# A change to a kernel

A Trainium2 kernel in Tile. Each change is traced through the code before it is run; then its result is given, and at the end why.

## The inputs

The reference program's inputs, by name, type and shape:

~~~text
x: float32 [6250, 256]
src: int32 [100000]
dst: int32 [100000]
L0_gnn_W: float32 [256, 256]
L0_mix_w_qkv: float32 [768, 256, 5]
L0_mix_bn_gamma: float32 [768]
L0_mix_bn_beta: float32 [768]
L0_mix_w_dw: float32 [768, 1, 5]
L0_mix_w_pw: float32 [768, 32, 1]
L0_mix_w_res: float32 [256, 512, 1]
L0_mix_b_res: float32 [256]
L0_ffn_W_gat: float32 [256, 16]
L0_ffn_att_src: float32 [4, 4]
L0_ffn_att_dst: float32 [4, 4]
L0_ffn_b_gat: float32 [16]
L0_ffn_ln_gamma: float32 [16]
L0_ffn_ln_beta: float32 [16]
L0_ffn_W1: float32 [4, 256, 512]
L0_ffn_b1: float32 [4, 512]
L0_ffn_W2: float32 [4, 512, 256]
L0_ffn_b2: float32 [4, 256]
L0_ffn_edge_index: int32 [2, 131072]
L1_gnn_W: float32 [2, 256, 256]
L1_gnn_b: float32 [2, 256]
L1_gnn_resW: float32 [256, 256]
L1_gnn_resb: float32 [256]
L1_mix_w_qkv: float32 [1536, 256]
L1_mix_w_out: float32 [256, 512]
L1_mix_b_out: float32 [256]
L1_ffn_gamma: float32 [256]
L1_ffn_beta: float32 [256]
L1_ffn_Wr: float32 [256, 8]
L1_ffn_br: float32 [8]
L1_ffn_W1: float32 [8, 256, 512]
L1_ffn_b1: float32 [8, 512]
L1_ffn_W2: float32 [8, 512, 256]
L1_ffn_b2: float32 [8, 256]
~~~

## The kernel

This version passes the check below. Parts that the changes do not touch are left out, as marked.

~~~python
import math
from contextlib import ExitStack, nullcontext
from types import SimpleNamespace
import concourse.bass as bass
import concourse.tile as tile
from concourse import mybir
from concourse._compat import with_exitstack
F32 = mybir.dt.float32
F32R = mybir.dt.float32r
BF16 = mybir.dt.bfloat16
I32 = mybir.dt.int32
U16 = mybir.dt.uint16
# ... lines 13 to 18 left out
PSUM = bass.MemoryType.PSUM
DRAM = bass.MemoryType.DRAM
P = 128
N = 6250
D = 256
NG = 49
NPAD = NG * P
LAST = N - (NG - 1) * P
NB = NG + 1
EPS = 1e-5
# ... lines 29 to 34 left out
MAIN = 788
# ... lines 36 to 38 left out
def chunks(total, size):
    return [(i, min(size, total - i)) for i in range(0, total, size)]
class Env:
    def __init__(self, ctx, tc):
        self.ctx, self.tc, self.nc = ctx, tc, tc.nc
        self.cp = ctx.enter_context(tc.tile_pool(name="consts", bufs=1))
        self.big = ctx.enter_context(tc.tile_pool(name="big", bufs=1))
        self.sp = ctx.enter_context(tc.tile_pool(name="small", bufs=2))
        self.dp = ctx.enter_context(tc.tile_pool(name="dram", bufs=1, space=DRAM))
        nc, cp = self.nc, self.cp
        self.iota = cp.tile([P, P], F32, name="iota")
        nc.gpsimd.iota(self.iota, pattern=[[1, P]], base=0, channel_multiplier=0,
                       allow_small_or_imprecise_dtypes=True)
        part = cp.tile([P, 1], F32, name="part")
        nc.gpsimd.iota(part, pattern=[[0, 1]], base=0, channel_multiplier=1,
                       allow_small_or_imprecise_dtypes=True)
        self.part = part
        self.ident = cp.tile([P, P], F32, name="ident")
        nc.vector.tensor_scalar(self.ident, self.iota, part, None, op0=ALU.is_equal)
        self.step = cp.tile([P, P], F32, name="step")
        nc.vector.tensor_scalar(self.step, self.iota, -1.0, part, op0=ALU.add, op1=ALU.is_equal)
        nc.vector.tensor_tensor(self.step, self.ident, self.step, op=ALU.subtract)
        nc.vector.tensor_scalar(self.step[:, :1], part, P - 1.0, None, op0=ALU.is_equal)
        nc.vector.tensor_scalar(self.step[:1, :1], self.step[:1, :1], 1.0, None, op0=ALU.add)
        nc.vector.tensor_scalar(self.step, self.step, 0.5, None, op0=ALU.mult)
        self.ones = cp.tile([P, P], F32, name="ones")
        nc.vector.memset(self.ones, 1.0)
        self.valid = cp.tile([P, 1], F32, name="valid")
        nc.vector.tensor_scalar(self.valid, part, float(LAST), None, op0=ALU.is_lt)
# ... lines 68 to 78 left out
    def small(self, like, tag):
        shape = list(like.shape)
        t = self.sp.tile([shape[0], math.prod(shape[1:])], F32, tag=tag, name=tag)
        return t if len(shape) == 2 else t.rearrange("p (a b) -> p a b", b=shape[2])
    def rsqrt(self, out, x, bias=0.0, floor=0.0, log=False):
        nc = self.nc
        v, t = self.small(x, "rs_v"), self.small(x, "rs_t")
        nc.vector.tensor_scalar(v, x, bias, floor, op0=ALU.add, op1=ALU.max)
        if log:
            nc.scalar.activation(t, v, AF.Ln)
            nc.scalar.activation(out, t, AF.Exp, scale=-0.5)
        else:
            nc.scalar.activation(t, v, AF.Sqrt)
            nc.vector.reciprocal(out, t)
        nc.vector.tensor_tensor(t, out, out, op=ALU.mult)
        nc.vector.tensor_tensor(t, t, v, op=ALU.mult)
        nc.vector.tensor_scalar(t, t, -0.5, 1.5, op0=ALU.mult, op1=ALU.add)
        nc.vector.tensor_tensor(out, out, t, op=ALU.mult)
# ... lines 97 to 99 left out
        self.rsqrt(out, ss, floor=1e-18, log=True)
        self.nc.vector.tensor_scalar(out, out, ATANH_MAX, 1.0, op0=ALU.mult, op1=ALU.min)
    def stats(self, mv, x, many=False):
# ... lines 103 to 105 left out
    def transpose2(self, out, x, pp, tag="tp", dve=False):
        nc = self.nc
        ps = pp.tile([P, 4, P], F32, tag=tag, bufs=2, name="tp")[:, :2]
# ... lines 109 to 114 left out
class Signs:
    def __init__(self, e, cp):
# ... lines 117 to 119 left out
        nc.vector.tensor_copy(bits[:, 7:], e.part)
# ... lines 121 to 126 left out
        for i, c in enumerate((7, 8, 9, 10, 11, 12, 6)):
            nc.vector.tensor_scalar(self.diag[:, i], e.ident, dq[:, c : c + 1], None, op0=ALU.mult)
        nc.vector.tensor_scalar(self.diag[:, 7], self.diag[:, 6], -1.0, None, op0=ALU.mult)
        nc.vector.tensor_scalar(self.diag[:, 8], e.ident, -1.0, None, op0=ALU.mult)
# ... lines 131 to 133 left out
class Bitonic:
    def __init__(self, e, X, pp, F, streams):
        self.e, self.nc, self.X, self.pp, self.F, self.streams = e, e.nc, X, pp, F, streams
        self.cur = {s: 0 for s in streams}
        self.levels = (F * P - 1).bit_length()
        self.hold = {}
# ... lines 140 to 146 stand in the diff
        return self.X[c], self.X[1 - c]
    def stage(self, s, d, k=None):
        a, o = self.swap(s)
        cols = slice(s[0] * P, s[1] * P)
        if k is None:
# ... lines 152 to 154 left out
        else:
            v = lambda t: t[:, cols].rearrange("p (m e s h d) -> p m e s h d", e=2, h=2, d=d, s=(1 << k) // (2 * d))
            va, vo = v(a), v(o)
            for u in range(2):
                self.minmax(va[:, :, u, :, 0], va[:, :, u, :, 1], vo[:, :, u, :, 0], vo[:, :, u, :, 1], up=u == 1)
    def sign(self, k, b):
# ... lines 161 to 167 left out
        return self.e.signs.diag[:, 8] if flip else self.e.ident
# ... lines 169 to 171 left out
            ps = self.pp.tile([P, 512], F32, tag="srt", bufs=2, name="srt_ps")
# ... lines 173 to 185 left out
        for ps, b0, n in self.hold[s]:
# ... lines 187 to 190 left out
    def first_wide(self, d):
        c = self.cur[self.streams[0]]
        a, t = self.X[c], self.X[1 - c]
        D, nb = d // P, self.F // P
        at = {b0 + i: ps[:, i * P : (i + 1) * P] for s in self.streams for ps, b0, n in self.hold[s] for i in range(n)}
# ... lines 196 to 203 left out
    def wide(self, d):
        for s in self.streams:
            a, o = self.swap(s)
        F = self.F
        at = F // (2 * d) * 2 * d
# ... lines 209 to 218 left out
    def work(self, run=0):
        w, S = [], self.streams
        stages = lambda s, top: [lambda c=c: self.stage(s, 1 << c) for c in range(top, -1, -1)]
        for s in S:
            w += [lambda k=k, c=c, s=s: self.stage(s, 1 << c, k) for k in range(1, 7) for c in range(k - 1, -1, -1)]
            w += stages(s, 6) + [lambda s=s: self.turn(s, 8)]
        for k in range(8, self.levels + 1):
            top = k - 8
            if top > 6:
                w.append(lambda top=top: self.first_wide(1 << top))
                w += [lambda c=c: self.wide(1 << c) for c in range(top - 1, 6, -1)]
            end = run.bit_length() - 1 if run and k == self.levels else 0
            for s in S:
                if top > 6:
                    w += stages(s, 6)[: 7 - end]
                else:
                    w += [lambda s=s, top=top: self.first(s, 1 << top)] + stages(s, top - 1)
                if run and k == self.levels:
                    continue
                w.append(lambda s=s: self.turn(s))
            if run and k == self.levels:
                break
            for s in S:
                w += [lambda s=s: self.first(s, 64)] + stages(s, 5)
# ... lines 243 to 250 stand in the diff
    def __init__(self, e, name, n_edges, run=1):
        self.e, self.name, self.n, self.run = e, name, n_edges, run
        self.C = (n_edges + P - 1) // P
        self.T = self.C + NG * run
        assert self.C % max(run, 1) == 0
# ... lines 256 to 260 left out
    def load_edges(self, t, ap, fill, most):
        nc, C = self.e.nc, self.C
        full, rest = self.n // C, self.n % C
# ... lines 264 to 267 left out
        if rest:
            nc.sync.dma_start(t[full : full + 1, :rest], ap[full * C :].rearrange("(o c) -> o c", o=1))
        nc.vector.tensor_scalar(t, t, float(most), None, op0=ALU.min)
    def prepare(self, wp, key_ap, other_ap, n_act=0):
        e, C, nc = self.e, self.C, self.e.nc
        X = self.X
        key = X[1].bitcast(I32)[:, :C]
        self.load_edges(key, key_ap, N, N)
        lane = X[0].bitcast(I32)[:, :C]
        nc.vector.tensor_scalar(lane, key, P - 1, None, op0=ALU.bitwise_and)
        lg = wp.tile([P, 2, C], BF16, tag=f"{self.name}_lg", name="s_lg")
        self.lanef, self.grp = lg[:, 0], lg[:, 1]
        self.lanes(lane, n_act)
        code = X[0].bitcast(I32)[:, :C]
        nc.vector.scalar_tensor_tensor(code, key, 2.0, lane, op0=ALU.mult, op1=ALU.subtract)
        nc.vector.tensor_scalar(key, key, 7, None, op0=ALU.arith_shift_right)
        nc.vector.tensor_copy(self.grp, key)
        nc.vector.tensor_scalar(code, code, 13, None, op0=ALU.logical_shift_left)
        oth = key
        self.load_edges(oth, other_ap, 0, N - 1)
        nc.vector.tensor_tensor(code, code, oth, op=ALU.bitwise_or)
    def lanes(self, lane, n_act):
        nc, C = self.e.nc, self.C
        n_act = n_act // 8 * 8 if n_act < C else C
# ... lines 292 to 295 left out
    def count(self, wp, pp, deg, n_act=0):
        e, C, nc = self.e, self.C, self.e.nc
        n_act = n_act // 8 * 8 if n_act < C else C
        ps = [pp.tile([P, NG], F32, tag="srt", bufs=2, name=f"deg_ps{i}") if m else None
              for i, m in enumerate((n_act, C - n_act))]
        iota8 = wp.tile([P, P if n_act < C else NG, 8], BF16, tag="iota8", name="iota8")
        nc.vector.tensor_copy(iota8, e.iota[:, : iota8.shape[1], None].to_broadcast(list(iota8.shape)))
        def mm(ps, l, og, c0, c):
            nc.tensor.matmul(ps, l, og[:, :, c], start=(c0 + c in (0, n_act)), stop=(c0 + c in (n_act - 1, C - 1)))
        self.begin_pairs(pp)
        def step(c0, n, act):
            og = wp.tile([P, NG, 8], BF16, tag="og", bufs=2, name="og")
            nc.vector.tensor_tensor(og[:, :, :n], iota8[:, :NG, :n],
                                    self.grp[:, None, c0 : c0 + n].to_broadcast([P, NG, n]), op=ALU.is_equal)
            self.count_pairs(wp, iota8, og, c0, n)
            if act:
                for c in range(n):
                    if c % 4 == 0:
                        ol = wp.tile([P, 4, P], BF16, tag="ola", bufs=2, name="ol")
                    nc.scalar.activation(ol[:, c % 4], e.iota, AF.Sign, bias=self.lanef[:, c0 + c : c0 + c + 1])
                    mm(ps[0], ol[:, c % 4], og, c0, c)
            else:
                ol = wp.tile([P, P, 8], BF16, tag="s_t", bufs=2, name="ol")
                nc.vector.tensor_tensor(ol[:, :, :n], iota8[:, :, :n],
                                        self.lanef[:, None, c0 : c0 + n].to_broadcast([P, P, n]), op=ALU.is_equal)
                for c in range(n):
                    mm(ps[1], ol[:, :, c], og, c0, c)
        def total():
            self.end_pairs(wp)
            if n_act < C:
                nc.vector.tensor_copy(deg, ps[1])
            if n_act:
                s = wp.tile([P, NG], F32, tag="runs", name="runs")
                nc.vector.tensor_copy(s, ps[0])
                d = pp.tile([P, NG], F32, tag="srt", bufs=2, name="runs_ps")
                nc.tensor.matmul(d, e.step, s, start=True, stop=True)
                if n_act < C:
                    nc.vector.tensor_tensor(deg, deg, d, op=ALU.add)
                else:
                    nc.vector.tensor_copy(deg, d)
        act, dve = chunks(n_act, 8), chunks(C - n_act, 8)
        w = [lambda c=c: step(*c, True) for c in act]
        more = [lambda c=c: step(n_act + c[0], c[1], False) for c in dve]
        at = len(more) / (len(w) + 1)
        mixed, j = [], 0
        for i, x in enumerate(w):
            while j < (i + 1) * at - 1:
                mixed.append(more[j])
# ... lines 344 to 360 stand in the diff
        need = wp.tile([P, 2, NG], F32, tag="need", name="need")
        nc.vector.tensor_copy(need[:, 0], need_i)
        n = wp.tile([P, 1], F32, tag="tiles_n", name="tiles_n")
        nc.vector.tensor_tensor(need[:, 1], need[:, 0], ps, op=ALU.add)
# ... lines 365 to 367 left out
        for r in range(self.run):
            nc.vector.tensor_scalar(need[:, 1], need[:, 0], -float(r * P), e.part, op0=ALU.add, op1=ALU.is_gt)
            at = wp.tile([P, NG], F32, tag="pad_at", name="pad_at")
            nc.vector.tensor_scalar(at, e.iota[:, :NG], 256.0, -256.0 * NG, op0=ALU.mult, op1=ALU.add)
            nc.vector.tensor_tensor(at, at, need[:, 1], op=ALU.mult)
            pad = X[:, C + r * NG : C + (r + 1) * NG]
            nc.vector.tensor_scalar(pad, at, 256.0 * NG + 128, None, op0=ALU.add)
            nc.vector.tensor_scalar(pad, pad, 13, N, op0=ALU.logical_shift_left, op1=ALU.bitwise_or)
        if F > T:
            nc.vector.memset(X[:, T:], (NG << 21) | (128 << 13) | N)
        self.fill(wp, (NG << 21) | (128 << 13) | N)
        self.mark()
    def fill(self, wp, code):
        nc, C = self.e.nc, self.C
        if self.n < C * P:
            full, rest = self.n // C, self.n % C
            last = wp.tile([1, C - rest], I32, tag="s_last", name="s_last")
            nc.vector.memset(last, code)
            nc.sync.dma_start(self.X[0].bitcast(I32)[full : full + 1, rest:C], last)
    def mark(self):
        X = self.X[0].bitcast(I32)
        self.e.nc.vector.tensor_tensor(X, X, self.e.signs.mark.to_broadcast([P, self.F]), op=ALU.bitwise_or)
# ... lines 390 to 399 stand in the diff
    def sort(self, pp):
        self.net = Bitonic(self.e, self.X, pp, self.F, self.streams)
        return self.net.work(self.run)
    def finish(self, wp):
        c = self.net.cur[self.streams[0]]
        self.decode(wp, self.X[c], self.X[1 - c])
# ... lines 406 to 414 left out
    def save_rows(self):
        X = self.X[self.net.cur[self.streams[0]]].bitcast(I32)
# ... lines 417 to 422 left out
    def part(self, t0, t1):
        p = Tiles.__new__(Tiles)
        p.e, p.T, p.run = self.e, t1 - t0, self.run
        p.gidx, p.dl, p.gts = self.gidx[:, t0:t1], self.dl[:, t0:t1], self.gts[:, t0:t1]
        return p
    def groups(self, t, engines=(DVE,)):
        n = min(REGS, self.T - t)
        _, regs = self.e.nc.values_load_multi_w_load_instructions(
# ... lines 431 to 433 left out
def blend(*works):
    return [w for _, w in sorted((((i + 0.5) / len(x), w) for x in works for i, w in enumerate(x)), key=lambda x: x[0])]
# ... lines 436 to 449 left out
class Halves(Sorted):
    LOW = 4
    HIGH_TILES = 592
    LOW_TILES = 320
    FIRST = 48
    def __init__(self, e, name, n_edges):
# ... lines 456 to 462 left out
        self.last = cp.tile([1, self.bins[1]], I32, name=f"{name}_last")
# ... lines 464 to 468 left out
    def temp(self, wp, shape, dt=I32):
        return wp.tile(shape, dt, tag="s_t", bufs=2, name="s_t")
    def prepare(self, wp, key_ap, other_ap, n_act=0):
        nc, C = self.e.nc, self.C
# ... lines 473 to 476 left out
        self.lanef, self.grp, self.sgrp = (lg[:, i, :C] for i in range(3))
# ... lines 478 to 497 left out
        self.pairs_ps = pp.tile([self.LOW, NG], F32, tag="srt", bufs=2, name="pairs_ps")
# ... lines 499 to 503 left out
        nc, C = self.e.nc, self.C
# ... lines 505 to 511 left out
    def pads(self, wp, pp, deg):
        e, C, F, nc, L = self.e, self.C, self.F, self.e.nc, self.LOW
        H, B = self.bins[0], sum(self.bins)
        ps = pp.tile([P, 512], F32, tag="srt", bufs=2, name="cnt_ps")
        nc.tensor.matmul(ps[:, :NG], e.ones, deg, start=True, stop=True)
        ps2 = pp.tile([P, 512], F32, tag="srt", bufs=2, name="cnt2_ps")
# ... lines 518 to 522 left out
        ni = wp.tile([P, B], I32, tag="ola", bufs=2, name="bins_i")
# ... lines 524 to 551 left out
        nc.vector.tensor_scalar(pad, pad, 14, N, op0=ALU.logical_shift_left, op1=ALU.bitwise_or)
# ... lines 553 to 575 left out
        nc.vector.tensor_scalar(o, o, float(self.FIRST), 255.0, op0=ALU.is_ge, op1=ALU.mult)
# ... lines 577 to 579 left out
        nc.vector.tensor_scalar(K, K, float(N), None, op0=ALU.min)
# ... lines 581 to 585 left out
    def rest(self, wp):
        return Tiles(self.e, wp, self.kept, self.kept_g, f"{self.name}_r", self.HIGH_TILES, self.T - self.HIGH_TILES)
    def more(self, i):
        return self.e.nc.values_load(self.n_tiles[:, i : i + 1], min_val=0, max_val=self.F,
                                     skip_runtime_bounds_check_because="the sort has as many tiles")
class Pairs:
    def __init__(self, srt):
        self.e, self.srt = srt.e, srt
# ... lines 594 to 598 left out
    def begin(self, wp):
        nc, e = self.e.nc, self.e
        self.iota = wp.tile([P, P, 8], BF16, name="pair_iota")
# ... lines 602 to 604 left out
    def build(self, wp, pp, tag, t0, T, keep):
        nc, srt = self.e.nc, self.srt
# ... lines 607 to 635 left out
    def sums(self, wp, pp, tag, table, acc):
        nc, L, srt = self.e.nc, self.srt.LOW, self.srt
        s = SimpleNamespace()
        def step(g):
            if g == 0:
                s.ps = [pp.tile([P, L, P], F32, tag=tag, bufs=2, name="pair_sum") for _ in range(2)]
            if g * L % REGS == 0:
                n = min(REGS, srt.bins[1] - g * L)
                _, s.regs = nc.values_load_multi_w_load_instructions(
                    srt.last[0:1, g * L : g * L + n], engines=[SP], min_val=0, max_val=srt.F,
                    skip_runtime_bounds_check_because="it is a tile, or the one after the last")
            x = wp.tile([P, D], F32, tag="pair_x", bufs=3, name="pair_x")
            nc.sync.dma_start(x, by_group(table, g, 1)[:, 0])
            m = wp.tile([P, L, P], F32, tag="pair_m", bufs=3, name="pair_m")
            for i in range(L):
                nc.sync.dma_start(m[:, i], self.blocks[bass.ds(s.regs[(g * L + i) % REGS] * P, P)])
            for k in range(2):
                nc.tensor.matmul(s.ps[k], x[:, k * P : (k + 1) * P], m, start=(g == 0), stop=(g == NG - 1))
        def end():
            for k in range(2):
# ... lines 656 to 658 left out
                for i in range(L):
                    nc.tensor.transpose(ps[:, i], o[:, i], self.e.ident)
                v = acc[:, :L, k * P : (k + 1) * P]
                nc.vector.tensor_tensor(v, v, ps, op=ALU.add)
        return [(lambda g=g: step(g), 2.6) for g in range(NG)] + [(end, 2.0)]
class Interleave:
    def __init__(self, work, steps, tc=None, ahead=0):
        self.tc, self.ahead = tc, ahead
        self.work = [w if isinstance(w, tuple) else (w, 1.0) for w in work]
        self.per = sum(w for _, w in self.work) / max(steps, 1)
        self.goal = self.done = 0.0
# ... lines 670 to 675 stand in the diff
                f()
            self.done += w
            self.at += 1
    def finish(self):
        while self.at < len(self.work):
            with self.tc.high_priority(offset=self.ahead) if self.ahead else nullcontext():
                self.work[self.at][0]()
            self.at += 1
def aggregate(e, srt, wp, pp, table, acc, works=(), bufs=8, ahead=1500, lag=0, early=0):
    nc = e.nc
    il = [Interleave(list(w), srt.T - early, e.tc, first) for w, first in works]
    split = table.shape[1] == 2 * D
    dt = F32R if split else F32
    regs, done = None, []
    for t in range(srt.T):
        with e.tc.high_priority(offset=ahead):
            if t % REGS == 0:
                regs = srt.groups(t)
            r = wp.tile([P, 2 if split else 1, D], dt, tag="rows", bufs=bufs, name="rows")
            nc.gpsimd.indirect_dma_start(
                out=r.bitcast(F32).rearrange("p a d -> p (a d)"), out_offset=None, in_=table[:],
                in_offset=bass.IndirectOffsetOnAxis(ap=srt.gidx[:, t : t + 1], axis=0))
# ... lines 698 to 702 left out
            first, last = t % srt.run == 0, t % srt.run == srt.run - 1
            i = t // srt.run % 2
            if first and i == 0:
                ps = pp.tile([P, 2, D], F32, tag="agg", bufs=2, name="agg")
            for k in range(r.shape[1]):
                mm = nc.tensor.matmul(ps[:, i], s[:, t % 4], r[:, k], start=first and k == 0,
# ... lines 709 to 719 left out
def layernorm_terms(e, name):
    mv = e.cp.tile([P, NG, 2], F32, tag="ln_mv", name=f"{name}_mv")
# ... lines 722 to 736 left out
        nc.vector.tensor_tensor(t["lo"], t["lo"], t["z2"], op=ALU.mult)
        nc.vector.tensor_scalar(t["lo"], t["lo"], 1.0 / (2 * k + 1), None, op0=ALU.add)
# ... lines 739 to 745 left out
    nc.vector.scalar_tensor_tensor(t["hi"], t["hi"], 0.5, t["b"], op0=ALU.mult, op1=ALU.mult)
# ... lines 747 to 750 left out
    nc.vector.tensor_tensor(f, f, t["hi"], op=ALU.mult)
def by_group(ap, g0, n):
    return ap[g0 * P : (g0 + n) * P].rearrange("(g l) d -> l g d", l=P)
def load_nodes(e, out, ap, g0, n):
# ... lines 755 to 758 left out
    if g0 + n == NG:
        nc.vector.memset(out[:, n - 1], 0.0)
        nc.sync.dma_start(out[:LAST, n - 1], ap[(NG - 1) * P :])
class Mix0:
    def __init__(self, e, wp, pp, hT, a):
        self.e, self.wp, self.pp, self.hT = e, wp, pp, hT
        nc = e.nc
        self.wq = wp.tile([P, 2, 768], F32, name="m_wq")
        nc.sync.dma_start(self.wq, a["m_wqkvT"].rearrange("(k p) o -> p k o", p=P))
        self.gb = wp.tile([P, 3, 6], F32, name="m_gb")
        nc.sync.dma_start(self.gb, a["m_chan"].rearrange("t (b p) -> p t b", p=P))
# ... lines 770 to 775 left out
        for b in range(6):
            nc.scalar.activation(self.pw[:, b], self.pw[:, b], AF.Copy, scale=self.gb[:, 2, b : b + 1])
        self.scale = wp.tile([P, 6], F32, name="m_scale")
        self.bias = wp.tile([P, 6], F32, name="m_bias")
# ... lines 780 to 824 stand in the diff
        nc.vector.tensor_tensor(self.bias, self.gb[:, 1], self.bias, op=ALU.subtract)
    def work(self):
        stages = []
        for g0, n in chunks(NG, 2):
            s = SimpleNamespace(g0=g0, n=n)
            first = [(lambda s=s: self.start(s), 0.0)]
            first += [(lambda s=s, b=b: self.channels(s, b), 0.5 * n) for b in range(6)]
            first += [(lambda s=s, i=i, x=x: self.rows(s, i, x), 1.0) for i in range(n) for x in (1, 0, 2)]
            second = [(lambda s=s: self.factors(s), 1.0)] + [(lambda s=s, i=i: self.ratio(s, i), 1.0) for i in range(n)]
            for i in range(n):
                second += [(lambda s=s, i=i: self.divide(s, i), 1.0), (lambda s=s, i=i: self.norm(s, i), 0.5)]
            second.append((lambda s=s: self.clip(s), 0.5))
            third = [(lambda s=s, i=i: self.project(s, i), 2.5) for i in range(n)]
            stages.append((first, second, third))
        w = []
        for c in range(len(stages) + 1):
            parts = [stages[c][0] if c < len(stages) else [], stages[c - 1][1] + stages[c - 1][2] if c else []]
            total = [sum(x[1] for x in p) or 1.0 for p in parts]
            at, done = [0, 0], [0.0, 0.0]
            while at[0] < len(parts[0]) or at[1] < len(parts[1]):
                k = min((k for k in range(2) if at[k] < len(parts[k])), key=lambda k: done[k] / total[k])
                w.append(parts[k][at[k]])
                done[k] += parts[k][at[k]][1]
                at[k] += 1
        return w
    def start(self, s):
        wp = self.wp
# ... lines 852 to 855 left out
    def channels(self, s, b):
        nc, g0, m, w = self.e.nc, s.g0, s.n, s.n * P
        ps = self.pp.tile([P, 512], F32, tag="mm", bufs=1, name="m_ps")
        for k in range(2):
            nc.tensor.matmul(ps[:, :w], self.wq[:, k, b * P : (b + 1) * P], self.hT[:, g0 : g0 + m, k, :],
                             start=(k == 0), stop=(k == 1))
        nc.scalar.activation(s.t[:, b, :w], ps[:, :w], AF.Relu, bias=self.bias[:, b : b + 1],
                             scale=self.scale[:, b : b + 1])
    def rows(self, s, i, j):
        nc, wp, t = self.e.nc, self.wp, s.t
# ... lines 866 to 886 left out
        e, nc, wp, n = self.e, self.e.nc, self.wp, s.n
# ... lines 888 to 902 left out
        d = self.wp.tile([P, D], F32, tag="m_d", bufs=1, name="m_d")
        nc.scalar.activation(d, y[:, D:], AF.Identity, scale=inv, bias=self.one)
        nc.scalar.activation(y, y, AF.Abs, scale=inv, bias=self.one)
        nc.scalar.activation(y, y, AF.Ln)
        nc.scalar.activation(y, y, AF.Exp, scale=-1.0)
# ... lines 908 to 925 left out
        e, nc, wp = self.e, self.e.nc, self.wp
        ps = self.pp.tile([P, 4, P], F32, tag="mo", bufs=1, name="m_oT_ps")
# ... lines 928 to 931 left out
        ps = self.pp.tile([P, 512], F32, tag="mo", bufs=1, name="m_ps")
# ... lines 933 to 939 left out
    def finish(self, c4):
        e, nc = self.e, self.e.nc
        rn = self.wp.tile([P, NG], F32, name="m_rn")
        e.rsqrt(rn, self.ss, floor=1e-30)
        nc.vector.tensor_tensor(c4, self.ss, rn, op=ALU.mult)
        nc.scalar.activation(c4, c4, AF.Tanh)
        nc.vector.tensor_scalar(c4, c4, MAXN, None, op0=ALU.min)
        nc.vector.tensor_tensor(c4, c4, rn, op=ALU.mult)
def layer0_first(e, a, srts, router, pairs):
    nc = e.nc
    s_src, s_dst, s_gat = srts
    deg_s = e.cp.tile([P, NG], F32, name="deg_s")
    deg_g = e.cp.tile([P, NG], F32, name="deg_g")
    c4 = e.cp.tile([P, NG], F32, name="c4")
    acc = e.slot("A", (NB, D), "acc0")
    hT = e.slot("B", (NG, 2, P), "hT")
    table = e.dp.tile([NPAD, D], F32, name="table0")
    mv, rs, nb = layernorm_terms(e, "ln0")
    with e.tc.tile_pool(name="p0", bufs=1) as wp, e.tc.tile_pool(name="p0_ps", bufs=1, space=PSUM) as pp:
        e.signs = Signs(e, wp)
        f = wp.tile([P, NG], F32, name="log_f")
        tscale = wp.tile([P, NG], F32, name="tscale")
        s_src.space(wp)
# ... lines 963 to 969 stand in the diff
                load_nodes(e, acc[:, g0 : g0 + n], a["x"], g0, n)
# ... lines 971 to 979 stand in the diff
            ss = w0.tile([P, NG], F32, name="xn_ss")
            nc.vector.tensor_tensor(ss, rs, rs, op=ALU.mult)
            nc.vector.scalar_tensor_tensor(ss, mv[:, :, 1], float(D), ss, op0=ALU.mult, op1=ALU.mult)
# ... lines 983 to 1003 stand in the diff
                if g % 4 == 3 or g == NG - 1:
                    g0, n = g // 4 * 4, g % 4 + 1
                    nc.sync.dma_start(by_group(table, g0, n), acc[:, g0 : g0 + n])
            net.finish()
            s_src.finish(wp)
        with e.tc.tile_pool(name="p1", bufs=1, reuse_waits="tile") as w1:
            mix.wp = w1
            gat = s_gat.all_work(w1, pp, a["edges"][1], a["edges"][0], deg_g) + [lambda: router.places(w1, pp, deg_g)]
            ft = hT.rearrange("p g k n -> p g (k n)")
            def residual(g0, n):
                x = w1.tile([P, 4, D], F32, tag="m_vv", bufs=2, name="x_in")
                load_nodes(e, x[:, :n], a["x"], g0, n)
# ... lines 1016 to 1027 stand in the diff
def top2_gates(e, wp, gates, s, before, n, E, rank=None):
    nc = e.nc
    gt = wp.tile([P, n, E, E], F32, tag="t2_gt", name="t2_gt")
    eq = wp.tile([P, n, E, E], F32, tag="t2_eq", name="t2_eq")
    other, own = s[:, :, None, :].to_broadcast([P, n, E, E]), s[:, :, :, None].to_broadcast([P, n, E, E])
    nc.vector.tensor_tensor(gt, other, own, op=ALU.is_gt)
    nc.vector.tensor_tensor(eq, other, own, op=ALU.is_equal)
    nc.vector.tensor_tensor(eq, eq, before[:, None].to_broadcast([P, n, E, E]), op=ALU.mult)
# ... lines 1036 to 1041 left out
    nc.vector.tensor_tensor(gates, s, m[:, :, None].to_broadcast([P, n, E]), op=ALU.subtract)
# ... lines 1043 to 1046 left out
    nc.vector.tensor_tensor(gates, gates, m[:, :, None].to_broadcast([P, n, E]), op=ALU.mult)
def before_mask(e, wp, E):
    b = wp.tile([P, E, E], F32, name="before")
    e.nc.gpsimd.iota(b, pattern=[[-1, E], [1, E]], base=0, channel_multiplier=0,
                     allow_small_or_imprecise_dtypes=True)
    e.nc.vector.tensor_scalar(b, b, 0.0, None, op0=ALU.is_lt)
    return b
class Router:
    CH = 80
    def __init__(self, e, srt):
        self.e, self.srt = e, srt
# ... lines 1058 to 1060 left out
        self.table = dram([NPAD, 20], "gat_table")
        self.target = dram([NPAD, 4], "gat_target")
        self.at_first = dram([self.slots + NPAD, 4], "gat_first")
        self.sums = dram([self.slots + 1, 24], "gat_sums")
# ... lines 1065 to 1093 left out
        nc.vector.tensor_scalar(tri, e.iota, e.part, None, op0=ALU.is_gt)
        ps = pp.tile([P, 2, NG], F32, tag="srt", bufs=2, name="gat_ps")
# ... lines 1096 to 1127 left out
        self.before = before_mask(self.e, wp, 4)
    def features(self, pp, yT, g0, n):
        nc = self.e.nc
        ps = pp.tile([P, 7, 24], F32, tag="o", bufs=2, name="gat_h")
# ... lines 1132 to 1172 left out
        r.node = n[:, 2:3]
# ... lines 1174 to 1179 left out
    def work(self, r, wp, last, step):
        e, nc, CH, W = self.e, self.e.nc, self.CH, r.W
        sums = self.sums[r.base : r.base + P * W].rearrange("(q j) c -> q j c", j=W)
# ... lines 1183 to 1185 left out
        for c0, w in chunks(W - sum(x[1] for x in ends), CH) + ends:
# ... lines 1187 to 1233 left out
    def after(self, ld, w):
        self.e.tc.add_manual_dep(ld.ins, w.ins.name,
# ... lines 1236 to 1240 left out
        ps = pp.tile([P, 512], F32, tag="srt", bufs=2, name="gat_uT")
# ... lines 1242 to 1253 left out
                ps = pp.tile([P, 512], F32, tag="srt", bufs=2, name="gat_uT")
# ... lines 1255 to 1268 left out
            ps = pp.tile([P, 2, 20], F32, tag="srt", bufs=2, name="gat_cT")
# ... lines 1270 to 1297 left out
        spread = lambda x: x[:, :, :, None].to_broadcast([P, n, 4, 4])
        over = lambda x: x[:, None, :].to_broadcast([P, n, 16])
        w = [t(4, f"gat_w{i}") for i in range(3)]
        m, den, agg, tmp = t(4, "gat_mx"), t(4, "gat_den"), t(16, "gat_agg"), t(16, "gat_tmp")
# ... lines 1302 to 1317 left out
        nc.vector.tensor_tensor(heads(agg), heads(agg), spread(den), op=ALU.mult)
        nc.vector.tensor_tensor(agg, agg, over(self.ln[:, 0]), op=ALU.add)
        mean, var = t(1, "gat_mean"), t(1, "gat_var")
        one = lambda x: x[:, :, 0]
        wide = lambda x: x.to_broadcast([P, n, 16])
        nc.vector.tensor_reduce(one(mean), agg, axis=AX.X, op=ALU.add)
        nc.vector.tensor_scalar(mean, mean, 1.0 / 16, None, op0=ALU.mult)
        nc.vector.tensor_tensor(agg, agg, wide(mean), op=ALU.subtract)
        nc.vector.tensor_tensor(tmp, agg, agg, op=ALU.mult)
        nc.vector.tensor_reduce(one(var), tmp, axis=AX.X, op=ALU.add)
        nc.vector.tensor_scalar(var, var, 1.0 / 16, None, op0=ALU.mult)
        e.rsqrt(one(mean), one(var), bias=EPS, log=True)
        nc.vector.tensor_tensor(agg, agg, wide(mean), op=ALU.mult)
# ... lines 1331 to 1338 left out
        self.e, self.wp, self.pp, self.E = e, wp, pp, E
        nc = e.nc
        self.w1 = e.slot("A", (2 * E, 512), f"{f}_w1")
        self.w2 = wp.tile([P, 4 * E, D], F32, name=f"{f}_w2")
        w1, w2 = a[f"{f}_W1"].rearrange("(c p) h -> p c h", p=P), a[f"{f}_W2"].rearrange("(c p) o -> p c o", p=P)
# ... lines 1344 to 1351 left out
        e, wp, pp, nc, E = self.e, self.wp, self.pp, self.e.nc, self.E
# ... lines 1353 to 1384 left out
        self.e, self.wp, self.pp, self.yT, self.a = e, wp, pp, yT, a
# ... lines 1386 to 1391 left out
    def work(self):
        w, old = [], None
        for x in range(4):
            w.append((lambda x=x: self.weights(x), 0.0))
            for g0, n in chunks(NG, 2):
                s = SimpleNamespace(x=x, g0=g0, n=n)
                for hb in range(4):
                    w.append((lambda s=s, hb=hb: self.hidden(s, hb), n))
                    if old is not None and hb % 2 and hb // 2 < old.n:
                        w.append((lambda s=old, j=hb // 2: self.result(s, j), 2.0))
                old = s
        return w + [(lambda s=old, j=j: self.result(s, j), 2.0) for j in range(old.n)]
    def weights(self, x):
        nc, wp, a = self.e.nc, self.wp, self.a
        self.w1 = wp.tile([P, 2, 512], F32, tag="f0_w1", bufs=2, name="f0_w1")
# ... lines 1407 to 1428 left out
def layer0_second(ctx, e, a, xs, acc, deg_s, router, s_dst, pairs):
# ... lines 1430 to 1436 left out
    with e.tc.tile_pool(name="p2a", bufs=1) as w0, e.tc.tile_pool(name="p2_ps", bufs=1, space=PSUM) as pp:
        router.weights(wp, a)
        ex = Experts0(e, w0, pp, yT, a)
        before = e.tc.tile_pool(name="p2p", bufs=1)
# ... lines 1441 to 1461 left out
        with e.tc.tile_pool(name="p2b", bufs=1) as w1:
# ... lines 1463 to 1483 left out
    with e.tc.tile_pool(name="p2t", bufs=1) as w0:
        router.two = w0.tile([P, 2, NG, 24], F32, name="gat_two")
        with e.tc.tile_pool(name="p2c", bufs=1) as w1, e.tc.tile_pool(name="p2c_ps", bufs=1, space=PSUM) as pp:
# ... lines 1487 to 1490 left out
        with e.tc.tile_pool(name="p2d", bufs=1, reuse_waits="tile") as w1, e.tc.tile_pool(name="p2d_ps", bufs=1, space=PSUM) as pp:
# ... lines 1492 to 1615 left out
ATT = 36
# ... lines 1617 to 1629 left out
    def work(self, pp, groups, again=False):
        self.pp = pp
        s = [SimpleNamespace(g=g, again=again) for g in groups]
        stages = (lambda s: self.features(s, 0), lambda s: self.features(s, 1), self.normalize, self.products)
        return staged([tuple(lambda s=s, f=f: f(s) for f in stages) for s in s], (2.2, 2.2, 1.0, 1.2))
# ... lines 1635 to 1887 left out
def layer1_first(ctx, e, a, s_dst, conv):
    nc, acc = e.nc, conv.acc
    accf = acc.rearrange("p g d -> p (g d)")
    with ExitStack() as inner:
# ... lines 1892 to 1896 left out
        with e.tc.tile_pool(name="l1r", bufs=1) as w2:
# ... lines 1898 to 1904 left out
        att = Attend1(e, mid.enter_context(e.tc.tile_pool(name="att", bufs=1, reuse_waits="tile")), conv, a)
        with e.tc.tile_pool(name="l1b", bufs=1) as w2, e.tc.tile_pool(name="l1b_ps", bufs=1, space=PSUM) as p2:
# ... lines 1907 to 1918 left out
        with e.tc.tile_pool(name="l1q", bufs=1) as w2:
            with e.tc.If(many > s_dst.HIGH_TILES):
                aggregate(e, s_dst.rest(w2), w2, conv.pp, conv.tables[1], accf, bufs=6)
        with e.tc.tile_pool(name="l1d", bufs=1) as w2, e.tc.tile_pool(name="l1d_ps", bufs=1, space=PSUM) as p2:
# ... lines 1923 to 1930 left out
        with (e.tc.tile_pool(name="l1e", bufs=1, reuse_waits="tile") as w2,
# ... lines 1932 to 2031 left out
~~~

## The check

Each version is built for the chip and then run in the instruction-level simulator with its race detector on. The run must end, and the outputs must be finite and agree with the reference within bounds. A version can fail by a data race, a semaphore race, a deadlock, NaN or inf, wrong values, a read of memory that it has not written, or a refusal by the build. The simulator fills memory that was never written with NaN and refuses most reads of bytes that still belong to an earlier tile. Tile gives a tile its slot at its first write; tiles of one tag take their slots in the order in which the code first writes them, while other ready work may be reordered; a deadlock over slots is found when the kernel is built.

## Change 1, to the kernel above

~~~diff
--- before.py
+++ after.py
@@ -140,7 +140,7 @@
     def minmax(self, lo, hi, olo, ohi, up=True):
         nc = self.nc
         nc.vector.tensor_tensor(olo, lo, hi, op=ALU.min if up else ALU.max)
-        nc.vector.tensor_tensor(ohi, lo, hi, op=ALU.max if up else ALU.min)
+        self.last = nc.vector.tensor_tensor(ohi, lo, hi, op=ALU.max if up else ALU.min)
     def swap(self, s):
         c = self.cur[s]
         self.cur[s] = 1 - c
@@ -243,8 +243,14 @@
                 w.append(lambda s=s, k=k: self.turn(s, k + 1 if k < self.levels else None))
         return w
 ACTN = 60
-ACT0 = 32
+ACT0 = 75
+STEPS = 4
+WAIT = 30.0
+CNT = 2.0
+NODES = 74
+AHEAD = 0
 EARLY1 = 80
+LAG1 = 0
 EARLY4 = 30
 class Sorted:
     MAIN = 848
@@ -344,17 +350,67 @@
                 j += 1
             mixed.append(x)
         return mixed + more[j:] + [total]
+    def bins_first(self, wp, pp, room, n_act):
+        e, C, nc = self.e, self.C, self.e.nc
+        self.iota8 = wp.tile([P, NG, 8], BF16, name="iota8")
+        nc.vector.tensor_copy(self.iota8, e.iota[:, :NG, None].to_broadcast([P, NG, 8]))
+        ones = wp.tile([P, P], BF16, name="ones_b")
+        nc.vector.memset(ones, 1.0)
+        room = room.bitcast(BF16)
+        at = room.shape[1] // (8 * NG)
+        room = room[:, : at * 8 * NG].rearrange("p (c g j) -> p c g j", g=NG, j=8)
+        more = wp.tile([P, -(-C // 8) - at, NG, 8], BF16, name="codes")
+        self.order = blend(chunks(n_act, 8), [(n_act + c, n) for c, n in chunks(C - n_act, 8)])
+        self.codes = {c: room[:, i] if i < at else more[:, i - at] for i, (c, _) in enumerate(self.order)}
+        self.counts = pp.tile([P, NG], F32, tag="mm", bufs=1, name="cnt_ps")
+        for c0, n in chunks(C, 8):
+            og = self.codes[c0]
+            nc.vector.tensor_tensor(og[:, :, :n], self.iota8[:, :, :n],
+                                    self.grp[:, None, c0 : c0 + n].to_broadcast([P, NG, n]), op=ALU.is_equal)
+            for c in range(n):
+                nc.tensor.matmul(self.counts, ones, og[:, :, c], start=(c0 + c == 0), stop=(c0 + c == C - 1))
+    def degrees(self, wp, pp, deg, n_act):
+        e, C, nc = self.e, self.C, self.e.nc
+        ps = [pp.tile([P, NG], F32, tag=tag, bufs=1, name="deg_ps") for tag in ("mo", "mm")]
+        iota = wp.tile([P, P, 8], BF16, name="iota_l")
+        nc.vector.tensor_copy(iota, e.iota[:, :, None].to_broadcast([P, P, 8]))
+        def act(c0, n):
+            for c in range(n):
+                if c % 4 == 0:
+                    ol = wp.tile([P, 4, P], BF16, tag="ola", bufs=3, name="ol")
+                nc.scalar.activation(ol[:, c % 4], e.iota, AF.Sign, bias=self.lanef[:, c0 + c : c0 + c + 1])
+                nc.tensor.matmul(ps[0], ol[:, c % 4], self.codes[c0][:, :, c], start=(c0 + c == 0),
+                                 stop=(c0 + c == n_act - 1))
+        def dve(c0, n):
+            ol = wp.tile([P, P, 8], BF16, tag="old", bufs=2, name="ol")
+            with e.tc.high_priority(offset=300):
+                nc.vector.tensor_tensor(ol[:, :, :n], iota[:, :, :n],
+                                        self.lanef[:, None, c0 : c0 + n].to_broadcast([P, P, n]), op=ALU.is_equal)
+            for c in range(n):
+                nc.tensor.matmul(ps[1], ol[:, :, c], self.codes[c0][:, :, c], start=(c0 + c == n_act),
+                                 stop=(c0 + c == C - 1))
+        def total():
+            if n_act < C:
+                nc.vector.tensor_copy(deg, ps[1])
+            s = wp.tile([P, NG], F32, tag="runs", name="runs")
+            nc.vector.tensor_copy(s, ps[0])
+            d = pp.tile([P, NG], F32, tag="mo", bufs=1, name="runs_ps")
+            nc.tensor.matmul(d, e.step, s, start=True, stop=True)
+            if n_act < C:
+                nc.vector.tensor_tensor(deg, deg, d, op=ALU.add)
+            else:
+                nc.vector.tensor_copy(deg, d)
+        return [lambda c=c: (act if c[0] < n_act else dve)(*c) for c in self.order] + [total]
     def begin_pairs(self, pp):
         pass
     def end_pairs(self, wp):
         pass
     def count_pairs(self, wp, iota8, og, c0, n):
         pass
-    def pads(self, wp, pp, deg):
+    def pads(self, wp):
         e, C, T, F, nc = self.e, self.C, self.T, self.F, self.e.nc
         X = self.X[0].bitcast(I32)
-        ps = pp.tile([P, NG], F32, tag="srt", bufs=2, name="cnt_ps")
-        nc.tensor.matmul(ps, e.ones, deg, start=True, stop=True)
+        ps = self.counts
         need_i = wp.tile([P, NG], I32, tag="need_i", name="need_i")
         nc.vector.tensor_scalar(need_i, ps, -1.0, None, op0=ALU.mult)
         nc.vector.tensor_scalar(need_i, need_i, self.run * P - 1, None, op0=ALU.bitwise_and)
@@ -390,10 +446,10 @@
     def all_work(self, wp, pp, key_ap, other_ap, deg):
         self.streams = [(0, self.F // P)]
         n_act = self.C if self.run else self.C * ACTN // 100
-        w = [(lambda: None, 30.0), lambda: self.prepare(wp, key_ap, other_ap, n_act)]
+        w = [(lambda: None, WAIT), lambda: self.prepare(wp, key_ap, other_ap, n_act)]
         count = []
         w.append(lambda: count.extend(self.count(wp, pp, deg, n_act)))
-        w += [(lambda i=i: count[i](), 2.0) for i in range(-(-self.C // 8) + 1)]
+        w += [(lambda i=i: count[i](), CNT) for i in range(-(-self.C // 8) + 1)]
         if self.run:
             return w + [lambda: self.pads(wp, pp, deg)] + self.sort(pp) + [lambda: self.finish(wp)]
         return w + [self.mark] + self.sort(pp) + [self.save_rows]
@@ -670,6 +726,8 @@
         self.at = 0
     def step(self):
         self.goal += self.per
+        self.step0()
+    def step0(self):
         while self.at < len(self.work) and self.done + self.work[self.at][1] / 2 <= self.goal + 1e-6:
             f, w = self.work[self.at]
             with self.tc.high_priority(offset=self.ahead) if self.ahead else nullcontext():
@@ -780,45 +838,51 @@
         self.ss = wp.tile([P, NG], F32, name="m_ss")
         self.one = wp.tile([P, 1], F32, name="m_one")
         nc.vector.memset(self.one, 1.0)
-    def batchnorm(self, h, wp, also):
+    def batchnorm(self, h, wp):
         e, pp, nc = self.e, self.pp, self.e.nc
-        sums = pp.tile([P, D], F32, tag="agg", bufs=2, name="m_sum")
-        for g in range(NG):
-            nc.tensor.matmul(sums, e.ones, h[:, g], start=(g == 0), stop=(g == NG - 1))
-            also()
-        mean = wp.tile([P, D], F32, name="m_mean")
-        nc.scalar.activation(mean, sums, AF.Copy, scale=1.0 / N)
-        cov_ps = [pp.tile([P, D], F32, tag="x", bufs=2, name=f"m_cov{k}") for k in range(2)]
-        for g in range(NG):
-            hc = wp.tile([P, D], F32, tag="m_hc", bufs=2, name="m_hc")
-            nc.vector.tensor_tensor(hc, h[:, g], mean, op=ALU.subtract)
-            r = P if g < NG - 1 else LAST
+        s = SimpleNamespace()
+        def total(g):
+            if g == 0:
+                s.sums = pp.tile([P, D], F32, tag="x", bufs=2, name="m_sum")
+            nc.tensor.matmul(s.sums, e.ones, h[:, g], start=(g == 0), stop=(g == NG - 1))
+        def middle():
+            s.mean = wp.tile([P, D], F32, name="m_mean")
+            nc.scalar.activation(s.mean, s.sums, AF.Copy, scale=1.0 / N)
+            s.cov = [pp.tile([P, D], F32, tag="x", bufs=2, name=f"m_cov{k}") for k in range(2)]
+        def spread(g):
             for k in range(2):
-                nc.tensor.matmul(cov_ps[k], hc[:r, k * P : (k + 1) * P], hc[:r], start=(g == 0), stop=(g == NG - 1))
-            also()
-        cov = wp.tile([P, 2, D], F32, name="m_cov")
-        for k in range(2):
-            nc.scalar.activation(cov[:, k], cov_ps[k], AF.Copy, scale=1.0 / N)
-        prod = wp.tile([P, 2, 768], F32, name="m_prod")
-        for k in range(2):
-            for c0, w in ((0, 512), (512, 256)):
-                ps = pp.tile([P, 512], F32, tag="mm", bufs=1, name="m_ps")
-                for j in range(2):
-                    nc.tensor.matmul(ps[:, :w], cov[:, j, k * P : (k + 1) * P], self.wq[:, j, c0 : c0 + w],
-                                     start=(j == 0), stop=(j == 1))
-                nc.vector.tensor_tensor(prod[:, k, c0 : c0 + w], ps[:, :w], self.wq[:, k, c0 : c0 + w], op=ALU.mult)
-        ps = pp.tile([P, 512], F32, tag="mm", bufs=1, name="m_ps")
-        mcol = wp.tile([P, 2], F32, name="m_mcol")
-        for k in range(2):
-            nc.tensor.transpose(ps[:, k * P : (k + 1) * P], mean[:, k * P : (k + 1) * P], e.ident)
-        nc.vector.tensor_copy(mcol, ps[:, : 2 * P].rearrange("p (k n) -> p k n", k=2)[:, :, 0])
-        mv = pp.tile([P, 2, 6], F32, tag="mm", bufs=1, name="m_mv")
+                nc.tensor.matmul(s.cov[k], h[:, g, k * P : (k + 1) * P], h[:, g], start=(g == 0), stop=False)
+        def moments():
+            less = wp.tile([1, D], F32, name="m_less")
+            nc.scalar.activation(less, s.mean[:1], AF.Copy, scale=-float(N))
+            for k in range(2):
+                nc.tensor.matmul(s.cov[k], s.mean[:1, k * P : (k + 1) * P], less, start=False, stop=True)
+            self.cov = self.wp.tile([P, 2, D], F32, name="m_cov")
+            for k in range(2):
+                nc.scalar.activation(self.cov[:, k], s.cov[k], AF.Copy, scale=1.0 / N)
+            ps = pp.tile([P, 512], F32, tag="agg", bufs=2, name="m_ps")
+            for k in range(2):
+                nc.tensor.transpose(ps[:, k * P : (k + 1) * P], s.mean[:, k * P : (k + 1) * P], e.ident)
+            self.mcol = self.wp.tile([P, 2], F32, name="m_mcol")
+            nc.scalar.activation(self.mcol, ps[:, : 2 * P].rearrange("p (k n) -> p k n", k=2)[:, :, 0], AF.Copy)
+        w = [lambda g=g: total(g) for g in range(NG)] + [middle]
+        return w + [lambda g=g: spread(g) for g in range(NG)] + [moments]
+    def norm_channels(self, wp):
+        e, pp, nc = self.e, self.pp, self.e.nc
+        mv = pp.tile([P, 2, 6], F32, tag="mo", bufs=1, name="m_mv")
         for b in range(6):
             c = slice(b * P, (b + 1) * P)
+            ps = pp.tile([P, 4, P], F32, tag="mm", bufs=1, name="m_ps")
             for k in range(2):
-                nc.tensor.matmul(mv[:, 0, b : b + 1], self.wq[:, k, c], mcol[:, k : k + 1], start=(k == 0), stop=(k == 1))
+                for j in range(2):
+                    nc.tensor.matmul(ps[:, k], self.cov[:, j, k * P : (k + 1) * P], self.wq[:, j, c],
+                                     start=(j == 0), stop=(j == 1))
+            prod = wp.tile([P, 2, P], F32, tag="m_d", bufs=1, name="m_prod")
+            nc.vector.tensor_tensor(prod, ps[:, :2], self.wq[:, :, c], op=ALU.mult)
             for k in range(2):
-                nc.tensor.matmul(mv[:, 1, b : b + 1], prod[:, k, c], e.ones[:, :1], start=(k == 0), stop=(k == 1))
+                nc.tensor.matmul(mv[:, 0, b : b + 1], self.wq[:, k, c], self.mcol[:, k : k + 1], start=(k == 0), stop=(k == 1))
+            for k in range(2):
+                nc.tensor.matmul(mv[:, 1, b : b + 1], prod[:, k], e.ones[:, :1], start=(k == 0), stop=(k == 1))
         e.rsqrt(self.scale, mv[:, 1], bias=EPS, floor=EPS, log=True)
         nc.vector.tensor_tensor(self.scale, self.scale, self.gb[:, 0], op=ALU.mult)
         nc.vector.tensor_tensor(self.bias, mv[:, 0], self.scale, op=ALU.mult)
@@ -963,7 +1027,8 @@
         s_gat.space(wp)
         mix = Mix0(e, wp, pp, hT, a)
         with e.tc.tile_pool(name="p0a", bufs=1) as w0:
-            s_src.prepare(w0, a["src"], a["dst"], s_src.C * ACT0 // 100)
+            n_act = s_src.C * ACT0 // 800 * 8
+            s_src.prepare(w0, a["src"], a["dst"], n_act)
             router.clear(w0)
             pairs.clear(w0)
             for g0, n in chunks(NG, 4):
@@ -971,9 +1036,8 @@
             nc.vector.memset(acc[:, NG], 0.0)
             w0T = w0.tile([P, 2, D], F32, name="w0")
             nc.sync.dma_start(w0T, a["g0_WT"].rearrange("(k p) o -> p k o", p=P))
-            for w in s_src.count(w0, pp, deg_s, s_src.C * ACT0 // 100):
-                w()
-            s_src.pads(w0, pp, deg_s)
+            s_src.bins_first(w0, pp, hT.rearrange("p g k n -> p (g k n)"), n_act)
+            s_src.pads(w0)
             for g in range(NG):
                 e.stats(mv[:, g], acc[:, g])
             layernorm_finish(e, mv, rs, nb)
@@ -983,21 +1047,30 @@
             logmap_factor(e, w0, f, ss)
             nc.vector.tensor_tensor(rs, rs, f, op=ALU.mult)
             nc.vector.tensor_tensor(nb, nb, f, op=ALU.mult)
-            nc.vector.tensor_scalar(deg_s, deg_s, 1.0, None, op0=ALU.add)
-            e.rsqrt(deg_s, deg_s)
             nc.vector.tensor_scalar(f, f, 0.25, None, op0=ALU.max)
             nc.vector.reciprocal(f, f)
-            nc.vector.tensor_tensor(tscale, deg_s, f, op=ALU.mult)
             e.log_table()
-            net = Interleave(s_src.sort(pp), 4 * NG)
-            for g in range(NG):
+            degs = s_src.degrees(w0, pp, deg_s, n_act)
+            net = Interleave(s_src.sort(pp), (1 + STEPS) * NG, e.tc, AHEAD)
+            def node(g):
                 nc.scalar.activation(acc[:, g], acc[:, g], AF.Identity, bias=nb[:, g : g + 1], scale=rs[:, g : g + 1])
                 e.transpose2(hT[:, g], acc[:, g], pp, tag="agg")
-                net.step()
-            mix.batchnorm(acc, w0, net.step)
+            rest = mix.batchnorm(acc, w0)
+            nodes = [f for g in range(NG) for f in (lambda g=g: node(g), rest[g])]
+            at = NODES * (len(degs) - 1) // 100
+            for w in degs[:4] + blend(degs[4:at], nodes) + blend(degs[at:-1], rest[NG:]):
+                with e.tc.issue_after(s_src.net.last.ins) if net.at else nullcontext():
+                    w()
+                net.goal += net.per * STEPS * NG / (len(degs) + 3 * NG + 1)
+                net.step0()
+            with e.tc.high_priority(offset=2000):
+                degs[-1]()
+                nc.vector.tensor_scalar(deg_s, deg_s, 1.0, None, op0=ALU.add)
+                e.rsqrt(deg_s, deg_s, log=True)
+                nc.vector.tensor_tensor(tscale, deg_s, f, op=ALU.mult)
             for g in range(NG):
                 net.step()
-                ps = pp.tile([P, D], F32, tag="x", bufs=2, name="t0_ps")
+                ps = pp.tile([P, D], F32, tag="agg", bufs=2, name="t0_ps")
                 for k in range(2):
                     nc.tensor.matmul(ps, hT[:, g, k], w0T[:, k], start=(k == 0), stop=(k == 1))
                 nc.scalar.activation(acc[:, g], ps, AF.Copy, scale=tscale[:, g : g + 1])
@@ -1016,12 +1089,12 @@
                 for j in range(n):
                     nc.vector.scalar_tensor_tensor(ft[:, g0 + j], ft[:, g0 + j], c4[:, g0 + j : g0 + j + 1], x[:, j],
                                                    op0=ALU.mult, op1=ALU.add)
-            mixed = mix.work() + [(lambda: mix.finish(c4), 0.5)]
+            mixed = [(lambda: mix.norm_channels(w1), 4.0)] + mix.work() + [(lambda: mix.finish(c4), 0.5)]
             mixed += [(lambda c=c: residual(*c), 1.0) for c in chunks(NG, 4)]
             accf = acc.rearrange("p g d -> p (g d)")
             with e.tc.If(s_src.many() > s_src.MAIN):
                 aggregate(e, s_src.part(s_src.MAIN, s_src.T), w1, pp, table, accf, bufs=6)
-            aggregate(e, s_src.part(0, s_src.MAIN), w1, pp, table, accf, ((gat, 400), (mixed, 0)), bufs=6, early=EARLY1)
+            aggregate(e, s_src.part(0, s_src.MAIN), w1, pp, table, accf, ((gat, 400), (mixed, 0)), bufs=6, lag=LAG1, early=EARLY1)
     return ft, acc, deg_s
 def normalize(e, out, xs, g, rs, nb):
     e.nc.scalar.activation(out, xs[:, g], AF.Identity, bias=nb[:, g : g + 1], scale=rs[:, g : g + 1])
~~~

### Trace

1. Hunks in order.
   - `minmax` keeps its second DVE instruction in `Bitonic.last`.
   - New constants, with `ACT0` 75.
   - New `bins_first` (codes in `room` and a `codes` tile, `counts` in PSUM tag `mm`) and `degrees` (PSUM `mo`, `mm`; SBUF tags `ola` bufs 3, `old` bufs 2).
   - `pads(self, wp)` reads `self.counts`.
   - `all_work` gets named weights, and `step0` is split out of `step`.
   - `batchnorm` becomes a list of closures (PSUM `x`, `agg`), with `norm_channels` apart (`mo`, `mm`, SBUF `m_d`).
   - `layer0_first` stores codes in `hT`, interleaves degrees, nodes and sort, moves `deg_s`/`tscale` later, and puts `t0_ps` on `agg`.
   - p1 starts `mixed` with `norm_channels`, and passes `lag=0`.

2. Sizes. The constructor call is left out; the inputs list 100000 edges, which gives C = 782. `part(s_src.MAIN, s_src.T)` with `MAIN = 848` needs T above 848; C = 782 with run = 2 gives T = 782 + 98 = 880 and is used as a working value. Then n_act = 782*75//800*8 = 73*8 = 584. The ACT chunks are 73, and the DVE chunks are 198/8, so 25, the last with n = 6 at c0 = 776. The total is 98, which equals `-(-C // 8)`.

3. Do the dictionary keys agree? `self.order` holds 0, 8, ..., 576 and 584, ..., 776. `chunks(C, 8)` visits 0, 8, ..., 776. Since n_act is a multiple of 8, every `self.codes[c0]` exists. The room is 49*256 fp32 = 50176 bytes = 25088 bf16, so at = 25088 // 392 = 64 exactly. `more` holds the other 34, indexed i - 64 from 0 to 33.

4. Is any code element read unwritten? The short chunk writes `og[:, :, :6]`, and `dve(776, 6)` reads c = 0..5. All others write eight. No stale byte is consumed.

5. Does `node(g)` overwrite a code in `hT` before its degree step is traced? This is the sharpest question, because a read traced after the write would take transposed data with every dependency satisfied. Code i occupies bytes 784i to 784i+783; `hT[:, g]` occupies 1024g to 1024g+1023.
   - degs has 99 entries and at = 74*98//100 = 72. `degs[:4]` runs first, then 68 degree steps are blended with 98 node/total entries.
   - Node g has key (2g+0.5)/98 and degree step 4+j has key (j+0.5)/68, so ahead of node g there are 4 + floor(1.388g - 0.153) + 1 steps.
   - g = 0: 4 done, codes 0 and 1 hit. g = 1: 4+1+1 = 6 done, highest byte 2047 in code 2. g = 24: 4+33+1 = 38 done, byte 25599 in code 32. g = 48: 4+66+1 = 71 done, byte 50175 in code 63.
   - The step slope 1.388 exceeds the byte slope 1.306, and the lead begins at 4, so no reader is late. Tile's access history orders the transposed write after the earlier matmul reads.
   - The position in `degs` equals the position in `order`, by `for c in self.order`.

6. Accumulation flags. ACT chunks keep their order inside `blend`, so `start` at c0 + c == 0 comes first and `stop` at 583 last in `mo`. DVE chunks run from 584 to 781 in `mm`. The two groups lie in different banks, so neither `first_mm` clears the other's bits; the Trainium skill's PSUM page makes the cleared region the whole bank.

7. Is `counts` what `ones` times `deg` was? Old: a lane-summed count per group. New: ones times (grp == g), over all partitions and columns. Both include the fill key N = 6250. All output partitions carry the sum, so `need_i` is unchanged. Lines 365 to 367 of `pads` are left out; no printed line there uses `pp` or `deg`.

8. Who still calls `pads(wp, pp, deg)`? `all_work` does, only if `self.run`. `Halves.pads` keeps three arguments. `s_gat` is saved through `save_rows`, the branch for run = 0, matching its Router use; its constructor call is left out.

9. PSUM slots. `mm`: `counts` is written, then read by `pads`, then `ps[1]` first written, then read by `total`, and only later `norm_channels`. `mo`: `ps[0]` is copied to `s` before `runs_ps` is written. `x` bufs 2: `m_sum`, `m_cov0`, then `m_cov1` waits for the `mean` activation, which is traced in `middle` before `spread(0)`. `agg` tiles are short-lived. In p0a `srt` is left to the sort. First-write order follows the code, and every release precedes its waiter.

10. Could `issue_after` close a cycle? Its edges run from later DVE work back to `net.last`, already traced. `if net.at` is true only after the first sort item, `stage(s, 1, 1)`, which goes through `minmax` and sets `last`. The `.ins` form appears in `after` too. An `old` tile waits only for matmuls of earlier steps, and those do not wait on it. No loop appears.

11. Covariance. Formerly the mean was subtracted and only LAST rows were used; now raw products are summed over all 128 rows. Are the padding rows zero? `load_nodes` sets `memset(out[:, n - 1], 0.0)`, and the old `sums` also ran over all rows with scale 1/N, so padding had to be zero after normalisation. `moments` adds mean times -N*mean with `start=False`, onto columns whose bits are set by `spread`, giving sum hh' - N*mm'. Cancellation in fp32 is mild if the channel means over the nodes are small.

12. Closure list: 49 totals, `middle`, 49 spreads, `moments` = 100. `nodes` takes rest[0..48], each total after its node; `rest[NG:]` has 51. Steps are 4 + 166 + 77 = 247 = 99 + 147 + 1, as the divisor says. The t0 loop overwrites `acc[:, g]` only after all `spread` calls are traced.

13. `norm_channels`: `ps[:, k]` completes both j before k = 1 starts, so clearing bits harms nothing. `prod` is read after both; it has one PSUM and one SBUF input, legal for VectorE, and is 1024 bytes, like `m_d`. Each `mv` column group finishes before the next begins. `self.cov` and `mcol` come from `self.wp` while that is still pool p0, since `mix.wp = w1` follows; they outlive p0a. `norm_channels` heads `mixed`, so `scale` and `bias` precede `channels`.

14. `deg_s`: `total` writes it, then +1, then `rsqrt(log=True)`, which copies x into `v` before writing `out`. `f` is already inverted, and `tscale` is made before the t0 loop. `Sign` after `log_table` is a matter for the compiler's table loads, which precede each activation that needs one.

15. Space: p0a gains about 26.7 KB for `codes`, plus small tiles, and loses `m_prod`, `m_hc`, `s_t`, `og`. The total cannot be formed from the printed lines.

16. Weighing. No fault was met. The riskiest access is the code storage in `hT`, closed by `degs[:4] + blend(degs[4:at], nodes)` with a lead of several codes. Remaining doubt sits in the SBUF total and unseen lines of `pads`. The forecast is a pass.

Verdict before the run: it passes the check (chance of passing: 80 in 100).

### Result

The version passed the check.

## Why change 1 passed

A near version produced NaN or inf:

~~~text
NonfiniteError: hT_103 has 25 nan elements, 0.3985969387755102%
~~~

From that version to this one (the hunks that bear on the fault; 5 others are left out):

~~~diff
--- before.py
+++ after.py
@@ -244,9 +244,12 @@
         return w
 ACTN = 60
-ACT0 = 72
+ACT0 = 75
 STEPS = 4
-NODES = 70
+WAIT = 30.0
+CNT = 2.0
+NODES = 74
 AHEAD = 0
 EARLY1 = 80
+LAG1 = 0
 EARLY4 = 30
 class Sorted:
@@ -1049,15 +1059,17 @@
             nodes = [f for g in range(NG) for f in (lambda g=g: node(g), rest[g])]
             at = NODES * (len(degs) - 1) // 100
-            for w in blend(degs[:at], nodes) + blend(degs[at:-1], rest[NG:]):
-                w()
+            for w in degs[:4] + blend(degs[4:at], nodes) + blend(degs[at:-1], rest[NG:]):
+                with e.tc.issue_after(s_src.net.last.ins) if net.at else nullcontext():
+                    w()
                 net.goal += net.per * STEPS * NG / (len(degs) + 3 * NG + 1)
                 net.step0()
-            degs[-1]()
-            nc.vector.tensor_scalar(deg_s, deg_s, 1.0, None, op0=ALU.add)
-            e.rsqrt(deg_s, deg_s, log=True)
-            nc.vector.tensor_tensor(tscale, deg_s, f, op=ALU.mult)
+            with e.tc.high_priority(offset=2000):
+                degs[-1]()
+                nc.vector.tensor_scalar(deg_s, deg_s, 1.0, None, op0=ALU.add)
+                e.rsqrt(deg_s, deg_s, log=True)
+                nc.vector.tensor_tensor(tscale, deg_s, f, op=ALU.mult)
             for g in range(NG):
                 net.step()
-                ps = pp.tile([P, D], F32, tag="x", bufs=2, name="t0_ps")
+                ps = pp.tile([P, D], F32, tag="agg", bufs=2, name="t0_ps")
                 for k in range(2):
                     nc.tensor.matmul(ps, hT[:, g, k], w0T[:, k], start=(k == 0), stop=(k == 1))
~~~

The easiest place to break was the code storage: `bins_first` puts the first 64 entries of `order` in `hT`, which `node(g)` overwrites. Tile's access tracking follows traced order, so a read traced after the write gets transposed data without any race. What keeps it right is `degs[:4] + blend(degs[4:at], nodes)`.

With the working C = 782, both versions blend 68 degree steps with 98 node entries. In the near version `blend(degs[:at], nodes)` gives node 0 the key 0.5/98, below degree step 0 at 0.5/68, so `node(0)` writes bytes 0 to 1023, codes 0 and 1, before either is read. Node 1 follows 2 steps but reaches code 2; node 10 follows 14 but reaches code 14. Now 4, 6 and 18 steps precede those nodes, against 2, 3 and 15 needed.

The message fits: 25 at 0.3986% means 6272 elements, which is 128 x 49, one operand `self.codes[c0][:, :, c]`. Low halves of fp32 words read as BF16 have an all-ones exponent about once in 256, near 24.5 elements. Which code was hit is not named; an early one is likely. The rule comes from the code's traced order plus Tile's dependency tracking.

On a chip. No chip run of this version is shown, and a pass in the simulator leaves that open.

The trace in hindsight. Step 5 decided it: it asked whether `hT[:, g]` is written before its codes are read, and its counts recompute as 4, 6, 38 and 71 steps done before nodes 0, 1, 24 and 48, against 2, 3, 33 and 64 needed. Step 2's C = 782 is a working value, and steps 5 and 12 rest on it. Step 8's run = 0 for `s_gat` rests on an unprinted constructor call, step 7 on left-out lines of `pads`, and step 15 formed no SBUF total. The pass settles that space sufficed, that `issue_after` closed no cycle, and that the raw-product covariance of step 11 stayed within bounds.

To carry over. When a buffer is lent to other data and its new writers are blended with the old data's readers, compute for the first writers how many readers are traced ahead and the highest byte each write reaches. Matching slopes are not enough without a lead at the start.
